# A change to a kernel

A Trainium2 kernel in raw Bass. Each change is traced through the code before it is run; then its result is given, and at the end why.

## The inputs

From the reference program:

~~~python
kernel_name = 'mk_audio_tower_d1_tok_audfeat1024_r4_675259'
~~~

The reference program's inputs, by name, type and shape:

~~~text
x: float32 [8, 750, 256]
L0_tok_W: float32 [256, 768]
L0_tok_b: float32 [256]
L0_attn_Wk: float32 [256, 256]
L0_attn_Wq: float32 [256, 256]
L0_attn_Wv: float32 [256, 256]
L0_attn_Wp: float32 [256, 256]
L0_attn_bp: float32 [256]
L0_ffn_w1: float32 [4, 256, 1024]
L0_ffn_b1: float32 [4, 1024]
L0_ffn_w2: float32 [4, 1024, 256]
L0_ffn_b2: float32 [4, 256]
L0_ffn_wr: float32 [256, 4]
L0_ffn_br: float32 [4]
~~~

## The kernel

This version passes the check below. Parts that the changes do not touch are left out, as marked.

~~~python
import numpy as np
import concourse.bass as bass
import concourse.mybir as mybir
from contextlib import ExitStack
fp32, fp32r, bf16 = mybir.dt.float32, mybir.dt.float32r, mybir.dt.bfloat16
i32, u32 = mybir.dt.int32, mybir.dt.uint32
ALU = mybir.AluOpType
ACT = mybir.ActivationFunctionType
AX = mybir.AxisListType
NB, T_IN, D = 8, 750, 256
SHIFTS = (0, 3, 6)
T = T_IN - SHIFTS[-1]
NT = 6
TT = T // NT
HALF = T // 2
NH, DH = 16, 16
NG, HG = 4, 4
KC = D // 128
EPS = 1e-5
NEG = -1.0e30
NE, TOP, H = 4, 2, 1024
NM = H // 128
DA = D + NE
XW = D + 8
CAP = NB * T + 384
BIG = 1 << 20
GATE_STEPS, PLACE_STEPS = 15, 11
assert TT * NT == T and TT <= 128 and HALF <= 512
NPART = 3
K_PARTS = (0, 1, 2, 0, 1, 0)
Q_PARTS = (2, 1, 0, 1, 0, 0)
assert sorted(zip(K_PARTS, Q_PARTS)) == [(k, q) for k in range(NPART) for q in range(NPART) if k + q < NPART]
ROWS = DH * len(K_PARTS)
HM = 128 // DH
MX = ([(5, h, 1, s * HALF, HALF) for h in range(HG) for s in range(2)]
      + [(4, h, 1, s * 310, 310) for h in range(HG) for s in range(2)]
      + [(i, h, 1, 0, (i + 1) * TT) for i in (3, 2) for h in range(HG)]
      + [(1, h, 2, 0, 2 * TT) for h in (0, 2)]
      + [(0, 0, 4, 0, TT)])
ST = ([[(0, h, s * HALF, HALF)] for h in range(HG) for s in range(2)]
      + [[(1, h, TT + s * 310, 310)] for h in range(HG) for s in range(2)]
      + [[(2, h, 2 * TT, 4 * TT)] for h in range(HG)]
      + [[(3, h, 3 * TT, 3 * TT), (5, h, 5 * TT, TT)] for h in range(HG)]
      + [[(4, h, 4 * TT, 2 * TT), (4, h + 1, 4 * TT, 2 * TT)] for h in (0, 2)])
NMX, NST = len(MX), len(ST)
MXB, STB, PAB = 2, 2, 2
assert (NG * NMX) % MXB == 0 and (NG * NST) % STB == 0
PV_ORDER = (0, 1, 2, 3, 5, 4)
PV_AFTER = (8, 16, 20, 24, 24, 26)
LEAD = 12
PV_LAG = 4
PB = 3
def part_at(n, t):
    return t if n // 2 % 2 == 0 else NPART - 1 - t
def later(value):
    return not isinstance(value, int) or value > 0
def mx_events(first, last):
    for u in range(first, last):
        yield "mx", u
        g, k = divmod(u, NMX)
        if g and k in (1, 3, 4):
            yield {1: "mx_row", 3: "mx_turn", 4: "mx_neg"}[k], g - 1
def front_events():
    yield "x_load", 0
    for p in range(2 * KC):
        yield "x", p
    for i in range(NT):
        yield "tok", i
    yield "x_load", 1
    yield "norm", 0
    for i in range(NT):
        yield "xn", i
    for n in range(4):
        yield "turn", n
    for p in range(3):
        yield "bias", p
    yield "h1_store", 0
    for m in range(KC):
        for n in range(4):
            yield "qk", 4 * m + n
        yield "load_stack", 2 * m
        yield "load_stack", 2 * m + 1
    yield from mx_events(0, NMX + LEAD)
def pv_events(g):
    for o in range(NT):
        yield NST * g + PV_AFTER[o] + PV_LAG, ("pv", (g, o))
    yield NST * (g + 1) + PV_LAG + 1, ("pv_copy", g)
def body_events(first, last):
    beside = {}
    def put(s, *event):
        beside.setdefault(s, []).append(event)
    for g in range(-1 if not first else 0, NG):
        for s, event in pv_events(g):
            if 0 <= s < NG * NST:
                put(s, *event)
    for i in range(NT):
        put(5 + i, "v", i)
        if not last:
            put(11 + 2 * i, "tok", i)
        if not first:
            put(23 + 2 * i, "proj", i)
    if not first:
        put(6, "fold", -1)
        put(10, "recip", -1)
        put(11, "spread_out", -1)
        put(14, "spread_in", -1)
        put(20, "scale", -1)
        put(19, "late_stack", NG - 1)
        put(36, "norm2", 0)
        for i, s in enumerate((39, 40, 42, 43, 45, 46)):
            put(s, "scale2", i)
        put(41, "h2_store", 0)
        for p, s in enumerate((48, 49, 51, 52)):
            put(s, "gate", p)
        put(54, "count", 0)
        put(55, "place", 0)
        put(56, "place", 1)
        for i, s in enumerate((58, 61, 64, 67, 71, 74, 78, 81, 84, 88, 91, 95)):
            put(s, "scatter", i)
    for g, s in ((0, 45), (1, 60), (2, 86)):
        put(s, "fold", g)
    put(73, "recip", 0)
    put(75, "spread_out", 0)
    put(79, "spread_in", 0)
    put(90, "scale", 0)
    for n, (load, split, store) in enumerate(((2, 11, 17), (22, 28, 34), (47, 57, 63), (66, 76, 85))):
        put(load, "wload", n)
        put(split, "wsplit", n)
        put(store, "wstore", n)
    put(73, "res_load", 0)
    if not last:
        for p in range(2 * KC):
            put(2 + 2 * p, "x", p)
        put(22, "norm", 0)
        for i in range(NT):
            put(24 + 2 * i, "xn", i)
        for n, s in enumerate((30, 32, 35, 36)):
            put(s, "turn", n)
        for p, s in enumerate((35, 36, 37)):
            put(s, "bias", p)
        put(53, "h1_store", 0)
        for n in range(4):
            put(38 + 3 * n, "qk", n)
            put(59 + 3 * n, "qk", n + 4)
        put(51, "load_stack", 0)
        put(72, "load_stack", 1)
        put(83, "load_stack", 2)
        put(97, "x_load", 1)
    else:
        for s, kind in ((68, "mx_row"), (70, "mx_turn"), (72, "mx_neg")):
            put(s, kind, NG - 1)
        for m, s in enumerate(W2_SLOT):
            put(s, "w2_load", m)
    mx_at = NMX + LEAD
    mx_end = NG * NMX if last else NG * NMX + NMX + LEAD
    for s in range(NG * NST):
        want = min(NMX + LEAD + (s + 1) * NMX // NST, mx_end)
        g, k = divmod(s, NST)
        yield "st", s
        yield from mx_events(mx_at, want)
        mx_at = max(mx_at, want)
        for o in range(NT):
            if PV_AFTER[o] == k + 1:
                yield "mask", (g, o)
        yield from beside.get(s, ())
def bank_in_turn(events):
    held, turning = [], False
    for e in events:
        if turning and e[0] in ("v", "proj", "tok", "turn", "qk", "h1_store", "load_stack", "h2_store",
                                  "norm2", "scale2", "gate", "count", "place", "scatter"):
            held.append(e)
            continue
        yield e
        if e[0] == "mx_turn":
            turning = True
        if e[0] == "mx_neg":
            turning = False
            yield from held
            held = []
def tail_events():
    for s, event in sorted(pv_events(-1)):
        if s >= 0:
            yield event
    yield "fold", -1
    yield "prelude", 0
    for kind in ("recip", "spread_out", "spread_in", "scale"):
        yield kind, -1
    for i in range(NT):
        yield "proj", i
    yield "h2_store", 0
    yield "norm2", 0
    for i in range(NT):
        yield "scale2", i
    for p in range(4):
        yield "gate", p
    yield "count", 0
    yield "gelu", 0
    for p in range(2):
        yield "place", p
    yield "table", 0
    for i in range(TOP * NT):
        yield "scatter", i
HOLDERS = ("tok", "turn", "qk", "v", "proj", "count", "mx_turn")
def bank_table():
    table, used = {}, [0]
    def emit(events, b, a):
        for kind, n in events:
            if kind in HOLDERS:
                table[kind, b, a, n] = used[0] % PAB
                used[0] += 1
    over_batches(None, emit)
    return table
def over_batches(eng, emit):
    emit(front_events(), 0, 0)
    for b in range(NB):
        emit(bank_in_turn(body_events(b == 0, b == NB - 1)), b, b + 1)
    emit(tail_events(), NB, NB + 1)
TILE, TB = 384, 3
NTL = (TOP * NB * T + NE * (TILE - 1)) // TILE
NCH = NE * NM
BEHIND = 2
W1RUN = 2048
L1B, HFB, HPB, XGB = 4, 4, 4, 3
KMAX = -(-NB * T // TILE)
W2_SLOT = (46, 50, 54, 58, 76, 80, 96, 100)
def expert_events():
    yield "const", 0
    yield "const", 1
    yield "turn", (0, 0)
    yield "turn", (0, 1)
    for t in range(NTL):
        for s in range(NM):
            yield "l1", t * NM + s
            if t and s < BEHIND:
                yield "l2", t * NM + s - BEHIND
                if s == BEHIND - 1:
                    yield "y", t - 1
            if s >= BEHIND:
                yield "l2", t * NM + s - BEHIND
            if s == 0:
                yield "offset", t
                if t:
                    yield "offs", t - 1
            if t + 1 < NTL and s in (3, 5):
                yield "turn", (t + 1, s // 2 - 1)
    yield "offs", NTL - 1
    for s in range(BEHIND):
        yield "l2", NTL * NM + s - BEHIND
    yield "y", NTL - 1
def layer(nc, xT, tokWT, tokW, tokb, wkT, wqT, wvT, wpT, wp, bp, bcols, wr, br, wall, h1_s, qk_s, r_s, out, ws, xs, b1T, b2, base):
    with ExitStack() as es:
        memory = ExitStack()
        def sb(name, shape, dt=fp32):
            return memory.enter_context(nc.sbuf_tensor(name, shape, dt))
        def ps(name, shape):
            return memory.enter_context(nc.psum_tensor(name, shape, fp32))
        def keep(name, shape, dt=fp32):
            return es.enter_context(nc.sbuf_tensor(name, shape, dt))
        def keep_bank(name, shape):
            return es.enter_context(nc.psum_tensor(name, shape, fp32))
        tokw = [sb(f"tokw{p}", [128, 3 * KC, DA], fp32r) for p in range(2)]
        qkvw = [sb(f"qkvw{p}", [128, 3 * KC, D], fp32r) for p in range(2)]
        xraw = sb("xraw", [128, KC, T_IN])
        xp = [sb(f"xp{p}", [128, KC, T_IN], fp32r) for p in range(2)]
        xn = sb("xn", [TT, NT, D])
        xnT = [sb(f"xnT{p}", [128, KC, T], fp32r) for p in range(2)]
        h1 = sb("h1", [TT, NT, DA])
        parts = sb("parts", [128, PB, NPART, HALF], bf16)
        rest = sb("rest", [128, 2, HALF])
        tokb_row = sb("tokb_row", [TT, DA])
        wraw = sb("wraw", [128, 512])
        whi = sb("whi", [128, 512], fp32r)
        wlo = sb("wlo", [128, 512], fp32r)
        kst, qst = [], []
        for g in range(NG):
            kst.append(sb(f"kst{g}", [ROWS + NPART, HG, T], bf16))
            qst.append(sb(f"qst{g}", [ROWS + NPART, HG, T], bf16))
        projw = sb("projw", [128, KC, DA])
        bp_row = sb("bp_row", [TT, DA])
        ident = sb("ident", [128, 128])
        mask_row = sb("mask_row", [TT, T], bf16)
        unused = sb("unused", [TT, 2, 4 * TT], bf16)
        power = sb("power", [TT, NT])
        stats = sb("stats", [TT, NT, 6])
        mv = sb("mv", [TT, NT, 2])
        veps = sb("veps", [TT, NT])
        rstd = sb("rstd", [TT, NT])
        vaug = sb("vaug", [TT, NT, NH, DH + 1])
        mxp = sb("mxp", [TT, 2, HG * NT, 2])
        mxg = sb("mxg", [TT, HG * NT])
        negr = sb("negr", [HG * NT, TT])
        negp = sb("negp", [HG * NT, NPART, TT], bf16)
        prob = {0: sb("prob0", [128, HG, T]), 1: sb("prob1", [128, HG, T - TT]),
                2: sb("prob2", [TT, HG, 4 * TT]), 4: sb("prob4", [TT, HG, 2 * TT])}
        prob35 = sb("prob35", [TT, HG, 4 * TT])
        spare = sb("spare", [128, 4 * T])
        yT = spare[:, 0:2 * T].rearrange("p (c t) -> p c t", c=2)
        praw = spare[:, 2 * T:4 * T].rearrange("p (c t) -> p c t", c=2)
        sums = sb("sums", [2 * HG * NT, TT])
        invs = sb("invs", [2 * HG * NT, TT])
        invb = sb("invb", [128, T])
        res = sb("res", [TT, NT, DA])
        wr_sb = sb("wr_sb", [128, KC, NE])
        bcol = sb("bcol", [128, KC, 2])
        wr_sum = sb("wr_sum", [TT, NE])
        br_row = sb("br_row", [TT, NE])
        earlier = sb("earlier", [TT, TT], bf16)
        every = sb("every", [TT, TT], bf16)
        ones = sb("ones", [128, TT])
        before = sb("before", [TT, NE, NE])
        restart = sb("restart", [TT, NE, NT])
        xrow = sb("xrow", [TT, NT, XW])
        stats2 = sb("stats2", [TT, NT, 6])
        mv2 = sb("mv2", [TT, NT, 2])
        veps2 = sb("veps2", [TT, NT])
        rstd2 = sb("rstd2", [TT, NT])
        logit = sb("logit", [TT, NT, NE])
        above = sb("above", [TT, NT, NE, NE])
        level = sb("level", [TT, NT, NE, NE])
        rank = sb("rank", [TT, NT, NE])
        chosen = sb("chosen", [TT, NE, NT])
        upto = sb("upto", [TT, NE, NT])
        rowsum = sb("rowsum", [TT, NE], bf16)
        picked = sb("picked", [TT, NT, NE])
        spot = [sb(f"spot{k}", [TT, NT, NE]) for k in range(TOP)]
        total = sb("total", [TT, NT])
        margin = sb("margin", [TT, NT, NE])
        tanh = sb("tanh", [TT, NT, NE])
        pre = sb("pre", [TT, NE])
        place = sb("place", [TT, TOP, NT], i32)
        mxb = [ps(f"mxb{i}", [128, 512]) for i in range(MXB)]
        stb = [ps(f"stb{i}", [128, 512]) for i in range(STB)]
        pvb = ps("pvb", [128, 2, 512])
        pabs = [ps(f"pab{i}", [128, 512]) for i in range(PAB)]
        pab = pabs[0]
        bank_at = bank_table()
        memory.close()
        w2p = [keep(f"w2p{p}", [128, NE, NM, D], fp32r) for p in range(2)]
        w1s = [keep("w1s0", [128, 2, KC, H], fp32r)]
        yo = keep("yo", [128, 2, TB, D])
        b1c = keep("b1c", [128, NCH])
        gb1 = keep("gb1", [128, NCH])
        gb1p = [keep(f"gb1p{p}", [128, NCH], fp32r) for p in range(2)]
        b2row = keep("b2row", [128, NE, D])
        crow = keep("crow", [128, NE, D])
        csum = keep("csum", [128, D])
        dall = keep("dall", [128, NE, D])
        ident2 = keep("ident2", [128, 128])
        padrow = keep("padrow", [128, TB, XW])
        acc = keep("acc", [128, TB, D])
        ecap = keep("ecap", [1, NE])
        eidx = keep("eidx", [1, NE])
        steps = keep("steps", [1, KMAX])
        tidx = keep("tidx", [1, NTL])
        one4 = keep("one4", [1, NE])
        cnt = keep("cnt", [1, NE])
        over = keep("over", [1, NE, KMAX])
        tiles_of = keep("tiles_of", [1, NE])
        upto_of = keep("upto_of", [1, NE])
        prev_of = keep("prev_of", [1, NE])
        past = keep("past", [1, NTL, NE - 1])
        owner = keep("owner", [1, NTL])
        rows = keep("rows", [1, NTL, NE])
        mine = keep("mine", [1, NTL, NE])
        table = keep("table", [1, 2 * NTL + NE], i32)
        w1s.append(keep("w1s1", [128, 2, KC, H], fp32r))
        xg = keep("xg", [128, XGB, TB, XW])
        x2T = [keep(f"x2T{p}", [128, 2, KC, TILE], fp32r) for p in range(2)]
        gcol = keep("gcol", [128, 2, TB])
        hf = keep("hf", [128, HFB, TILE])
        hp = [keep(f"hp{p}", [128, HPB, TILE], fp32r) for p in range(2)]
        offs = keep("offs", [128, 2, TB, D])
        rb = keep_bank("rb", [128, 512])
        l1b = [keep_bank(f"l1b{i}", [128, 512]) for i in range(L1B)]
        yb = [keep_bank(f"yb{i}", [128, 512]) for i in range(TB)]
        def sem(name):
            return es.enter_context(nc.semaphore(name))
        w_loaded, w_top, w_split = sem("w_loaded"), sem("w_top"), sem("w_split")
        rows_loaded, zeroed, consts = sem("rows_loaded"), sem("zeroed"), sem("consts")
        x_loaded, x_top, x_split = sem("x_loaded"), sem("x_top"), sem("x_split")
        tok_full, tok_evac, bn_done, aggr_done = sem("tok_full"), sem("tok_evac"), sem("bn_done"), sem("aggr_done")
        veps_ready, rstd_ready, xn_ready = sem("veps_ready"), sem("rstd_ready"), sem("xn_ready")
        h1_bias, h1_stored = sem("h1_bias"), sem("h1_stored")
        turn_full, turn_top, turn_evac = sem("turn_full"), sem("turn_top"), sem("turn_evac")
# ... lines 385 to 417 left out
        TABLE_STEPS = 15
        def owner_of(eng, t):
            return eng.value_load(table[0:1, NTL + t:NTL + t + 1], min_val=0, max_val=NE - 1)
        def row_ids(t):
            return [xg[:, t % XGB, i, D:D + 1].bitcast(u32) for i in range(TB)]
# ... lines 423 to 428 left out
        def _(sp):
            sp.dma_start(tok_stage[:, :, 0:D], tokWT.rearrange("(c p) d -> p c d", p=128)).then_inc(w_loaded, 16)
            for n, w in enumerate((wkT, wqT, wvT)):
                sp.dma_start(qkv_stage[:, KC * n:KC * n + KC, :], w.rearrange("(c p) d -> p c d", p=128)).then_inc(w_loaded, 16)
            sp.dma_start(tokb_row[:, 0:D], tokb.partition_broadcast(TT)).then_inc(rows_loaded, 16)
# ... lines 434 to 440 left out
            def emit(events, b, a):
                for kind, n in events:
                    if kind == "qk":
                        sp.wait_ge(qk_low, a * 8 + n + 1)
                        sp.dma_start(qk_s[a, n // 2 % 2, n // 4, :, :, :, n % 2 * HALF:(n % 2 + 1) * HALF]
                                     .rearrange("t r h c -> (r h) t c"),
                                     parts[:, (a * 8 + n) % PB, :, :]).then_inc(parts_stored[(a * 8 + n) % PB], 16)
                    if kind in ("load_stack", "late_stack"):
                        to = a if kind == "load_stack" else b
                        for i in range(PB):
                            sp.wait_ge(parts_stored[i], 16 * ((to * 8 + n // 2 * 4 + 3 - i) // PB + 1))
# ... lines 452 to 459 left out
                    if kind == "fold":
# ... lines 461 to 470 left out
                        for h in range(HG):
                            sp.dma_start(yT[DH * (row + h):DH * (row + h + 1), n % NG // 2, :],
                                         praw[2 * DH * h:2 * DH * h + DH, n % 2, :]).then_inc(folded[n % 2], 16)
                    if kind == "spread_out":
                        sp.wait_ge(inv_ready, 2 * b + n + 1)
                        sp.dma_start(r_s[:, :], invs[:, :]).then_inc(inv_stored, 16)
                    if kind == "spread_in":
                        sp.wait_ge(inv_stored, 16 * (2 * b + n + 1))
                        if later(2 * b + n):
                            sp.wait_ge(scaled, 2 * b + n)
                        sp.dma_start(invb[:, :], r_s.rearrange("(h i) q -> h (i q)", i=NT).unsqueeze(1)
                                     .broadcast_to([2 * HG, DH, T])).then_inc(invb_loaded, 16)
                    if kind == "mx_neg":
                        sp.wait_ge(neg_split, b * (4 * NG) + 4 * (n + 1))
                        for t in range(NPART):
# ... lines 486 to 516 left out
        def _(pool):
# ... lines 518 to 544 left out
            def emit(events, b, a):
                for kind, n in events:
# ... lines 547 to 561 left out
                    if kind == "bias":
# ... lines 563 to 566 left out
                        pool.tensor_tensor(h1[:, 2 * n:2 * n + 2, :], h1[:, 2 * n:2 * n + 2, :],
                                           bp_row[:, :].unsqueeze(1).broadcast_to([TT, 2, DA]), ALU.add).then_inc(h1_bias, 1)
                    if kind == "norm2":
                        pool.wait_ge(veps2_ready, b)
                        pool.tensor_tensor(rstd2[:, :], veps2[:, :], power[:, :], ALU.pow).then_inc(rstd2_ready, 1)
                    if kind == "scatter":
# ... lines 573 to 576 left out
                        pool.indirect_dma_start(
                            out=xs, out_offset=bass.IndirectOffsetOnAxis(ap=place[:, k, i:i + 1].bitcast(u32), axis=0),
                            in_=xrow[:, i, :], in_offset=None, bounds_check=NE * CAP - 1).then_inc(scattered, 16)
                    if kind == "mask":
# ... lines 581 to 587 left out
                        pool.affine_select(out=edge, in_=edge, compare_op=ALU.is_ge, fill=0.0, base=0,
                                           pattern=[[0, HG], [1, TT]], channel_multiplier=-1).then_inc(mask_done, 1)
                    if kind == "scale":
                        pool.wait_ge(invb_loaded, 16 * (2 * b + n + 1))
                        pool.tensor_tensor(yT[:, n % 2, :], yT[:, n % 2, :], invb[:, :], ALU.mult).then_inc(scaled, 1)
                    if kind == "wsplit":
# ... lines 594 to 598 left out
                        pool.tensor_tensor(wlo[:, :], wraw[:, :], whi[:, :].bitcast(fp32), ALU.subtract).then_inc(wlo_ready, 1)
                    if kind == "qk":
                        pool.wait_ge(qk_evac, a * 8 + n + 1)
                        pool.tensor_copy(parts[:, (a * 8 + n) % PB, part_at(n, 1), :], rest[:, n % 2, :]).then_inc(qk_mid, 1)
# ... lines 603 to 627 left out
        def _(act):
# ... lines 629 to 633 left out
            def emit(events, b, a):
                for kind, n in events:
                    held, at = {"place": ("count", 0), "mx_neg": ("mx_turn", n)}.get(kind, (kind, n))
                    if held in HOLDERS:
                        pab = pabs[bank_at[held, b, a, at]]
                    if kind == "st":
# ... lines 640 to 651 left out
                        else:
                            dst = prob[j][0:TT, h, q0 - TT * j:q0 - TT * j + w]
                        act.activation(dst, src, ACT.Exp, scale=DH ** -0.5).then_inc(exp_done, 1)
                    if kind == "x_load" and a + n < NB:
                        if a + n:
                            act.wait_ge(x_split, (a + n) * KC)
                        for c in range(KC):
                            act.dma_start(xraw[:, c, :], xT[a + n, 128 * c:128 * c + 128, :]).then_inc(x_loaded, 16)
                    if kind == "h1_store":
                        act.wait_ge(h1_bias, 3 * a + 3)
                        act.dma_start(h1_s[a].rearrange("(i p) d -> p i d", p=TT), h1[:, :, :]).then_inc(h1_stored, 16)
                    if kind == "res_load":
                        if later(b):
                            act.wait_ge(h2_stored, b * 16)
# ... lines 666 to 668 left out
                        act.dma_start(res[:, :, :], h1_s[b].rearrange("(i p) d -> p i d", p=TT)).then_inc(res_loaded, 16)
                    if kind == "h2_store":
                        act.wait_ge(proj_evac, b * NT)
                        act.dma_start(out[b - 1].rearrange("(i p) d -> p i d", p=TT), res[:, :, 0:D]).then_inc(h2_stored, 16)
# ... lines 673 to 676 left out
                    if kind == "wstore":
                        act.wait_ge(wlo_ready, b * 4 + n + 1)
                        for w, half in enumerate((whi, wlo)):
                            act.dma_start(ws[b, :, w, 512 * n:512 * n + 512], half[:, :].bitcast(fp32)).then_inc(wsplit_stored, 16)
                    if kind == "pv_copy":
# ... lines 682 to 693 left out
                    if kind == "turn":
                        act.wait_ge(turn_full, a * 4 + n + 1)
                        c, half = n % 2, n // 2
                        act.activation(xnT[0][:, c, half * HALF:(half + 1) * HALF], pab[:, 0:HALF], ACT.Copy).then_inc(turn_top, 1)
                    if kind == "qk":
                        act.wait_ge(qk_full, a * 8 + n + 1)
                        if a * 8 + n >= PB:
                            act.wait_ge(parts_stored[(a * 8 + n) % PB], 16 * ((a * 8 + n) // PB))
                        act.activation(parts[:, (a * 8 + n) % PB, part_at(n, 0), :], pab[:, 0:HALF], ACT.Copy).then_inc(qk_top, 1)
                    if kind == "count":
                        act.wait_ge(gate_step, (b - 1) * GATE_STEPS + 13)
                        if later(b - 1):
                            act.wait_ge(place_step, (b - 1) * PLACE_STEPS)
                        act.activation(tanh[:, :, :], margin[:, :, :], ACT.Tanh, scale=0.5).then_inc(tanh_ready, 1)
                    if kind == "prelude":
                        act.dma_start(b1c[:, :], b1T).then_inc(small_loaded, 16)
# ... lines 710 to 715 left out
        def _(dve):
# ... lines 717 to 732 left out
            def emit(events, b, a):
                for kind, n in events:
                    held, at = {"place": ("count", 0), "mx_neg": ("mx_turn", n)}.get(kind, (kind, n))
                    if held in HOLDERS:
                        pab = pabs[bank_at[held, b, a, at]]
                    if kind == "tok":
# ... lines 739 to 744 left out
                        if n == NT - 1:
# ... lines 746 to 749 left out
                            dve.tensor_scalar(veps[:, :], mv[:, :, 1], EPS, None, ALU.add).then_inc(veps_ready, 1)
                    if kind == "xn":
                        if n == 0:
                            dve.wait_ge(rstd_ready, a + 1)
                            if later(a):
                                dve.wait_ge(turn_full, a * 4)
                        dve.tensor_scalar(xn[:, n, :], h1[:, n, 0:D], mv[:, n, 0:1], rstd[:, n:n + 1],
                                          ALU.subtract, ALU.mult).then_inc(xn_ready, 1)
                    if kind == "turn":
                        dve.wait_ge(turn_top, a * 4 + n + 1)
                        c, half = n % 2, n // 2
                        dve.tensor_tensor(xnT[1][:, c, half * HALF:(half + 1) * HALF], pab[:, 0:HALF],
                                          xnT[0][:, c, half * HALF:(half + 1) * HALF].bitcast(fp32),
                                          ALU.subtract).then_inc(turn_evac, 1)
                    if kind == "qk":
                        dve.wait_ge(qk_top, a * 8 + n + 1)
                        if later(a * 8 + n - 1):
# ... lines 767 to 769 left out
                    if kind == "mx":
# ... lines 771 to 775 left out
                        for e in range(heads):
                            src = mxb[n % MXB][0:TT, e * w:(e + 1) * w]
                            top = mxp[:, n // NMX % 2, (h + e) * NT + i, slot:slot + 1]
                            if k0 + w == (i + 1) * TT:
                                done = dve.tensor_tensor_reduce(out=unused[:, n % 2, e * w:(e + 1) * w], in0=src, in1=mask_row[:, T - w:T], scale=1.0,
                                                                scalar=-3.0e38, op0=ALU.add, op1=ALU.max, accum_out=top)
                            else:
                                done = dve.tensor_reduce(top, src, AX.X, ALU.max)
                        done.then_inc(mx_red, 1)
                    if kind == "mx_row":
                        dve.wait_ge(mx_red, b * (NG * NMX) + (n + 1) * NMX)
                        if later(b * NG + n):
                            dve.wait_ge(max_full, b * NG + n)
                        dve.tensor_reduce(mxg[:, :], mxp[:, n % 2, :, :], AX.X, ALU.max).then_inc(row_max, 1)
                    if kind == "mx_neg":
                        at = b * (4 * NG) + 4 * n
                        dve.wait_ge(max_full, b * NG + n + 1)
# ... lines 793 to 801 left out
                        dve.tensor_tensor(negp[:, 2, :], negr[:, :], negp[:, 1, :], ALU.subtract).then_inc(neg_split, 1)
                    if kind == "recip":
                        for i in range(2):
                            dve.wait_ge(folded[i], 16 * (HG + 1) * (2 * b + n + 1))
                        if later(2 * b + n):
                            dve.wait_ge(inv_stored, 16 * (2 * b + n))
                        dve.reciprocal(invs[:, :], sums[:, :]).then_inc(inv_ready, 1)
                    if kind == "proj":
                        dve.wait_ge(proj_full, b * NT + (n + 1 - NT))
                        if n == 0:
# ... lines 812 to 814 left out
                        dve.bn_stats(stats2[:, n, :], res[:, n, 0:D]).then_inc(bn2_done, 1)
                    if kind == "norm2":
                        dve.wait_ge(bn2_done, b * NT)
                        for i in range(NT):
# ... lines 819 to 828 left out
                    if kind == "gate":
# ... lines 830 to 862 left out
                        if n == 3:
# ... lines 864 to 869 left out
                            dve.tensor_tensor_scan(upto[:, :, :].rearrange("p e i -> p (e i)"), restart[:, :, :].rearrange("p e i -> p (e i)"),
                                                   chosen[:, :, :].rearrange("p e i -> p (e i)"), 0.0, ALU.mult, ALU.add
                                                   ).then_inc(gate_step, 1)
                    if kind == "place":
                        g = (b - 1) * PLACE_STEPS
                        small = [TT, NT, NE]
# ... lines 876 to 886 left out
                        if n == 1:
# ... lines 888 to 891 left out
                            for k in range(TOP):
                                with nc.allow_low_precision(reason="whole numbers below 2**24"):
                                    dve.tensor_reduce(place[:, k, :], spot[k][:, :, :], AX.X, ALU.add).then_inc(place_step, 1)
                            dve.wait_ge(tanh_ready, b)
                            dve.tensor_scalar(tanh[:, :, :], tanh[:, :, :], 0.5, 0.5, ALU.mult, ALU.add).then_inc(place_step, 1)
# ... lines 897 to 935 left out
        def _(pe):
# ... lines 937 to 957 left out
            def take_bank(pab, by, value):
                k = pabs.index(pab)
                if bank_by[k] is not None:
                    pe.wait_ge(*bank_by[k])
                bank_by[k] = (by, value)
            def split_product(out, lhs, rhs):
                steps = [(c, x, w) for c in range(len(lhs[0])) for x, w in ((0, 0), (0, 1), (1, 0))]
                for n, (c, x, w) in enumerate(steps):
                    done = nc.tensor.matmul(out, lhs[x][c], rhs[w][c], start=(n == 0), stop=(n == len(steps) - 1))
                return done
            def emit(events, b, a):
                for kind, n in events:
                    held, at = {"place": ("count", 0), "mx_neg": ("mx_turn", n)}.get(kind, (kind, n))
                    if held in HOLDERS:
                        pab = pabs[bank_at[held, b, a, at]]
# ... lines 973 to 979 left out
                    if kind == "turn":
# ... lines 981 to 983 left out
                        for i in range(3):
                            done = nc.tensor.transpose(pab[:, TT * i:TT * i + TT], xn[:, 3 * half + i, 128 * c:128 * c + 128],
                                                       ident[0:TT, 0:TT])
                        done.then_inc(turn_full, 1)
                    if kind == "qk":
                        m, which, half = n // 4, n // 2 % 2, n % 2
                        pe.wait_ge(turn_evac, a * 4 + 2 * half + 2)
# ... lines 991 to 995 left out
                    if kind == "v":
                        pe.wait_ge(turn_evac, b * 4 + 4)
                        take_bank(pab, v_evac, b * NT + n + 1)
                        split_product(pab[0:TT, 0:D],
                                      [[xnT[p][:, c, TT * n:TT * n + TT] for c in range(KC)] for p in range(2)],
                                      [[qkvw[p][:, 2 * KC + c, :] for c in range(KC)] for p in range(2)]).then_inc(v_full, 1)
                    if kind == "proj":
                        if n == 0:
                            pe.wait_ge(scaled, 2 * b)
# ... lines 1005 to 1008 left out
                        done.then_inc(proj_full, 1)
                    if kind == "count":
                        pe.wait_ge(gate_step, (b - 1) * GATE_STEPS + 14)
                        take_bank(pab, place_step, (b - 1) * PLACE_STEPS + 2)
                        nc.tensor.matmul(pab[0:TT, 0:NE], earlier[:, :], rowsum[:, :], start=True, stop=True)
                        nc.tensor.matmul(pab[0:TT, NE:2 * NE], every[:, :], rowsum[:, :], start=True, stop=True).then_inc(count_full, 1)
                    if kind == "mx":
# ... lines 1016 to 1025 left out
                        done.then_inc(mx_full, 1)
                    if kind == "mx_turn":
                        pe.wait_ge(row_max, b * NG + n + 1)
                        take_bank(pab, neg_split, b * (4 * NG) + 4 * n + 2)
# ... lines 1030 to 1082 left out
        def _(pool):
            rows_out = out.rearrange("b t d -> (b t) d")
            pool.wait_ge(h2_stored, NB * 16)
            for t in range(NTL):
                pool.wait_ge(xg_loaded[t % XGB], 16 * (t // XGB + 1))
                if t:
                    pool.wait_ge(out_stored, t * TB * 16)
                for i, ids in enumerate(row_ids(t)):
                    pool.indirect_dma_start(out=acc[:, i, :], out_offset=None, in_=rows_out,
                                            in_offset=bass.IndirectOffsetOnAxis(ap=ids, axis=0),
                                            bounds_check=NB * T - 1, oob_is_err=False).then_inc(acc_loaded[i], 16)
                for i in range(TB):
                    pool.wait_ge(acc_loaded[i], (t + 1) * 16)
                    pool.wait_ge(y_evac, t * TB + i + 1)
                    pool.tensor_tensor(acc[:, i, :], acc[:, i, :], yo[:, t % 2, i, :], ALU.add).then_inc(acc_added, 1)
                for i, ids in enumerate(row_ids(t)):
                    pool.wait_ge(acc_added, t * TB + i + 1)
                    pool.indirect_dma_start(out=rows_out, out_offset=bass.IndirectOffsetOnAxis(ap=ids, axis=0),
# ... lines 1101 to 1104 left out
        def _(act):
            owners = {}
            for kind, n in expert_events():
# ... lines 1108 to 1116 left out
                if kind == "offs":
# ... lines 1118 to 1122 left out
                    for i in range(TB):
                        act.activation(offs[:, n % 2, i, :], dall[:, bass.ds(owners[n], 1), :], ACT.Copy,
                                       scale=gcol[:, n % 2, i:i + 1]).then_inc(offs_ready, 1)
                if kind == "turn":
                    t, c = n
# ... lines 1128 to 1183 left out
        def _(pe):
            pe.wait_ge(table_step, TABLE_STEPS)
            owners = {}
            for kind, n in expert_events():
# ... lines 1188 to 1214 left out
                if kind == "l1":
# ... lines 1216 to 1222 left out
                    passes = [(c, x, w) for c in range(KC) for w, x in ((0, 0), (0, 1), (1, 0))]
                    for k, (c, x, w) in enumerate(passes):
                        done = nc.tensor.matmul(l1b[n % L1B][:, 0:TILE], w1s[t % 2][:, w, c, 128 * m:128 * m + 128],
                                                x2T[x][:, t % 2, c, :], start=(k == 0), stop=(k == len(passes) - 1))
# ... lines 1227 to 1242 left out
def program(nc, x, tok_WT, tok_W, tok_b, WkT, WqT, WvT, WpT, Wp, bp, bcols, wr, br, wall, b1T, b2, out):
    h1_s = nc.dram_tensor("h1_s", [NB, T, DA], fp32, kind="Internal").ap()
    r_s = nc.dram_tensor("r_s", [2 * HG * NT, TT], fp32, kind="Internal").ap()
    qk_s = nc.dram_tensor("qk_s", [NB, 2, KC, NPART, DH, HM, T], bf16, kind="Internal").ap()
    ws = nc.dram_tensor("ws", [2 * NE, 128, 2, KC * H], fp32, kind="Internal").ap()
    xs = nc.dram_tensor("xs", [NE * CAP, XW], fp32, kind="Internal").ap()
    with ExitStack() as es:
        base = es.enter_context(nc.sbuf_tensor("base", [TT, NE], fp32))
        layer(nc, x, tok_WT, tok_W, tok_b, WkT, WqT, WvT, WpT, Wp, bp, bcols, wr, br, wall,
              h1_s, qk_s, r_s, out, ws, xs, b1T, b2, base)
def kernel(x, L0_tok_W, L0_tok_b, L0_attn_Wk, L0_attn_Wq, L0_attn_Wv, L0_attn_Wp, L0_attn_bp,
# ... lines 1254 to 1269 left out
    args = [nc.dram_tensor(name, a.shape, mybir.dt.from_np(a.dtype), kind="ExternalInput").ap()
            for name, a in arrays.items()]
    out = nc.dram_tensor("out", (NB, T, D), fp32, kind="ExternalOutput").ap()
# ... lines 1273 to 1275 left out
~~~

## The check

Each version is built for the chip and then run in the instruction-level simulator with its race detector on. The run must end, and the outputs must be finite and agree with the reference within bounds. A version can fail by a data race, a semaphore race, a deadlock, NaN or inf, wrong values, a read of memory that it has not written, or a refusal by the build. The simulator fills memory that was never written with NaN and refuses most reads of bytes that still belong to an earlier tile. The race detector takes semaphore waits and drains, with what follows from them, as order. Queue order serves between TensorE's matmuls and transposes, except in the row-tile case below; on another engine it does not order a compute instruction's write after an earlier compute instruction's read, whatever the distance. It also counts as data races, when nothing orders them, two engines on one PSUM bank and 32-partition quadrant, reads included; two matmuls from different row tiles of one tiling mode into one bank and quadrant; and two Pool instructions in which different Q7 cores both read or both write the same 16 partitions, the cores being counted from each operand's start partition. A wait on an engine's compute instruction covers its earlier compute instructions. Most reads of SBUF or PSUM bytes last written under another tensor's name are refused, padding included.

## Change 1, to the kernel above

~~~diff
--- before.py
+++ after.py
@@ -98,53 +98,53 @@
         if not last:
             put(11 + 2 * i, "tok", i)
         if not first:
-            put(23 + 2 * i, "proj", i)
+            put(37 + 2 * i, "proj", i)
     if not first:
+        put(1, "scale", -2)
         put(6, "fold", -1)
         put(10, "recip", -1)
         put(11, "spread_out", -1)
         put(14, "spread_in", -1)
-        put(20, "scale", -1)
+        put(22, "scale", -1)
         put(19, "late_stack", NG - 1)
-        put(36, "norm2", 0)
-        for i, s in enumerate((39, 40, 42, 43, 45, 46)):
+        put(50, "norm2", 0)
+        for i, s in enumerate((52, 53, 55, 56, 58, 59)):
             put(s, "scale2", i)
-        put(41, "h2_store", 0)
-        for p, s in enumerate((48, 49, 51, 52)):
+        put(54, "h2_store", 0)
+        for p, s in enumerate((61, 62, 64, 65)):
             put(s, "gate", p)
-        put(54, "count", 0)
-        put(55, "place", 0)
-        put(56, "place", 1)
-        for i, s in enumerate((58, 61, 64, 67, 71, 74, 78, 81, 84, 88, 91, 95)):
+        put(68, "count", 0)
+        put(70, "place", 0)
+        put(71, "place", 1)
+        for i, s in enumerate((73, 75, 78, 80, 83, 86, 88, 91, 94, 96, 99, 102)):
             put(s, "scatter", i)
-    for g, s in ((0, 45), (1, 60), (2, 86)):
+    for g, s in ((0, 50), (1, 60), (2, 86)):
         put(s, "fold", g)
-    put(73, "recip", 0)
-    put(75, "spread_out", 0)
-    put(79, "spread_in", 0)
-    put(90, "scale", 0)
-    for n, (load, split, store) in enumerate(((2, 11, 17), (22, 28, 34), (47, 57, 63), (66, 76, 85))):
+    put(67, "recip", 0)
+    put(68, "spread_out", 0)
+    put(75, "spread_in", 0)
+    for n, (load, split, store) in enumerate(((2, 11, 17), (22, 28, 34), (47, 57, 63), (66, 72, 88))):
         put(load, "wload", n)
         put(split, "wsplit", n)
         put(store, "wstore", n)
-    put(73, "res_load", 0)
+    put(77, "res_load", 0)
     if not last:
         for p in range(2 * KC):
             put(2 + 2 * p, "x", p)
         put(22, "norm", 0)
         for i in range(NT):
-            put(24 + 2 * i, "xn", i)
-        for n, s in enumerate((30, 32, 35, 36)):
+            put(24 + i, "xn", i)
+        for n, s in enumerate((27, 28, 30, 31)):
             put(s, "turn", n)
-        for p, s in enumerate((35, 36, 37)):
+        for p, s in enumerate((29, 30, 31)):
             put(s, "bias", p)
-        put(53, "h1_store", 0)
+        put(41, "h1_store", 0)
         for n in range(4):
-            put(38 + 3 * n, "qk", n)
-            put(59 + 3 * n, "qk", n + 4)
-        put(51, "load_stack", 0)
+            put(33 + 3 * n, "qk", n)
+            put(66 + 3 * n, "qk", n + 4)
+        put(48, "load_stack", 0)
         put(72, "load_stack", 1)
-        put(83, "load_stack", 2)
+        put(84, "load_stack", 2)
         put(97, "x_load", 1)
     else:
         for s, kind in ((68, "mx_row"), (70, "mx_turn"), (72, "mx_neg")):
@@ -181,6 +181,7 @@
     for s, event in sorted(pv_events(-1)):
         if s >= 0:
             yield event
+    yield "scale", -2
     yield "fold", -1
     yield "prelude", 0
     for kind in ("recip", "spread_out", "spread_in", "scale"):
~~~

### Trace

1. The hunks, in order.
   - `proj` moves from slots 23..33 to 37..47 (`yT`, pab banks, `res`).
   - `scale` 0 leaves slot 90 and becomes `scale` -2 at slot 1 of the next body. `scale` -1 moves from 20 to 22 (`yT`, `invb`, `scaled`).
   - `norm2`, `scale2`, `h2_store` and `gate` move about 13 slots later. `count` moves from 54 to 68, and `place` from 55/56 to 70/71. The scatters run at 73..102.
   - `fold` 0 moves to 50, `recip` 0 to 67, `spread_out` 0 to 68 and `spread_in` 0 to 75. The last `wsplit`/`wstore` move to 72/88, and `res_load` to 77.
   - `xn` runs at 24..29, `turn` at 27, 28, 30, 31, `bias` at 29..31 and `h1_store` at 41. `qk` runs at 33..42 and 66..75, and `load_stack` 0 and 2 at 48 and 84.
   - The tail gains `scale` -2 before `fold` -1.

2. Index of the moved scale. In body b+1, n = -2 gives 2(b+1)-2 = 2b, the index of the old `scale` 0 in body b. `n % 2` is 0, so `yT[:, 0, :]` is unchanged. `spread_in` -1 in body b waits `scaled` >= 2b-1, which `scale` -2 supplies from slot 1 before slot 14. `proj` waits `scaled` >= 2b, supplied by slot 22 before slot 37. Body 0 omits it and the tail adds it with b = 8. The counts close.

3. Does `invb` or `yT` get overwritten early? `spread_in` waits on `scaled`, so `invb` is safe. `fold` 0 at 50 stands after the last `proj` at 47, but its waits are left out. `pv_copy` 0 stands at 26+5 = 31 and `pv_copy` 2 at 83, so `fold` 0 at 50 lies between the write and the reuse of praw half 0.

4. `r_s` in DRAM: what orders `spread_out` -1 (slot 11) after the read by `spread_in` 0 (slot 75 of the body before)? Among printed lines only `pool.wait_ge(invb_loaded, ...)` in `scale` waits on that read's own semaphore. Formerly the wait at slot 90 stood ahead of the Pool masks at 93..103. If pv waits on those masks, that led through `pv_copy`, `fold` -1 and `recip` -1 to `spread_out`. Now it stands at slot 1, behind all group 3 masks. `spread_out` itself waits only on `inv_ready`. As to the one SP queue, the Trainium skill's DMA page says DMAs are not ordered across the 16 engines and names the completion semaphore as the ordering.

5. Step 4 is not yet a certainty. A Pool increment in slots 2..8, from the `x` events, could still reach DVE before `recip` -1 at 10. The engine of `x` and the waits of `fold` (461-470) are left out. The race is therefore possible, at body 1 slot 11, and remains open.

6. The xn and turn move. `turn` 0 at 27 transposes xn 0..2, written at 24..26. `turn` 2 at 30 uses xn 3..5, written at 27..29. `bias` 0, 1, 2 at 29, 30, 31 touch rows 0-1, 2-3, 4-5 after their xn events. Each producer precedes its consumer in the common event order. `h1_store` waits `h1_bias` >= 3a+3 and follows at 41.

7. Stacks. `qk` 0..3 at 33, 36, 39, 42 precede `load_stack` 0 at 48, and `qk` 7 at 75 precedes `load_stack` 2 at 84. Group 0 is last read at slot 25. The next batch's mx units start at u = 108, near slot 67. No order is inverted.

8. Gate, count and place. `gate` 3 is at 65 and `count` at 68. Does anything fall between `count` and `place`? NMX = 8+8+8+2+1 = 27, NST = 26, and `want = 39 + (s+1)*27//26`.
   - s = 69: 1890//26 = 72, want = 111, so u = 111 is not yet emitted.
   - s = 70: 1917//26 = 73, want = 112, so u = 111 is emitted. divmod(111, 27) = (4, 3), which yields `mx_turn` 3.
   - s = 71: 1944//26 = 74, want = 113. u = 112 has k = 4, which yields `mx_neg` 3.

   The mx events of a slot come before its `beside` events. In middle bodies `mx_turn` 3 therefore precedes `place` 0 at slot 70. `bank_in_turn` lists "place" among the held kinds, so both place events are emitted only after `mx_neg` at 71.

9. Which bank does `mx_turn` 3 take? `bank_table` numbers holders modulo PAB = 2. From slot 68 the holders are `count`, `qk` 5 (66+3 = 69) and `mx_turn` 3 (70). No proj, tok, turn or v stands there, since those end by 47. With `count` on bank k, `qk` 5 gets 1-k and `mx_turn` 3 gets k again.

10. Is that reuse harmless? At `count`, PE records `take_bank(pab, place_step, (b - 1) * PLACE_STEPS + 2)`. At `mx_turn`, `take_bank` runs `pe.wait_ge(*bank_by[k])`. In body 1 that is `place_step` >= 2. `place_step` is 0 there, because no place event has run. PE stops at this wait before its transposes.

11. Who could release PE? `place` is in the DVE stream, after `mx_neg` 3. `mx_neg` begins with `dve.wait_ge(max_full, b * NG + n + 1)`, which is 8 in body 1. The line raising `max_full` is partly left out, but `mx_row` and `mx_neg` use it as the count of `mx_turn` results, which PE has not reached. ACT's tanh for `count` raises only `tanh_ready`, and the printed `place_step` increments are DVE's. The cycle is: PE `mx_turn` needs `place`, `place` stands behind DVE `mx_neg`, and `mx_neg` needs PE `mx_turn`.

12. Did the old slots avoid this? `count` 54 and `place` 55/56 lay clear of the turn window 70..71 and of u = 84 at slot 44, so the pair was never split. In the last body the explicit `put(70, "mx_turn")` is appended after `put(70, "place", 0)`, so place comes first there. Bodies 1..6 carry the cycle.

13. Remaining places. `res_load` at 77 follows `scale2` at 59 and `h2_store` at 54. The scatters end at 102, ahead of the next `scale2` at 52. No new operand, engine or allocation appears, so there is no space or legality question.

14. Ranking. The `r_s` write is met earlier, at body 1 slot 11, but its lack of order depends on unseen lines. The bank cycle at body 1 slots 70-71 follows from the event arithmetic, `take_bank` and the hold list on every schedule. The forecast is a hang of PE and DVE in body 1, with a data race on `r_s` as the main alternative.

Verdict before the run: it deadlocks (chance of passing: 4 in 100).

### Result

The version deadlocked.

~~~text
DeadlockException: Deadlock detected!
simulate(): machine quiescent with 41 timeline(s) still parked — deadlock:
  core 0 I-12054: parked on SemWait { wait: SyncWait { sync_type: semaphore, id: 173, ant_name: Some("place_step"), wait_mode: sem_ge_imm, wait_value: Some(2), wait_reg: None }, receive_overhead_ns: 29 }
  core 0 I-1396: parked on SemWait { wait: SyncWait { sync_type: semaphore, id: 140, ant_name: Some("exp_done"), wait_mode: sem_ge_imm, wait_value: Some(176), wait_reg: None }, receive_overhead_ns: 35 }
  core 0 I-273: parked on SemWait { wait: SyncWait { sync_type: semaphore, id: 137, ant_name: Some("neg_split"), wait_mode: sem_ge_imm, wait_value: Some(32), wait_reg: None }, receive_overhead_ns: 0 }
[cut]
~~~

## Trying a fix

Steps 8 to 11 found it. In body 1, `place_step` 2 is PE's wait from `take_bank`. `neg_split` 32 = 16 + 4*4 is SP's wait in `mx_neg` 3. `exp_done` 176 = 104 + 72 likely belongs to Pool's mask at slot 71. The list is cut. Step 4's unordered `r_s` write is mended too.

~~~diff
--- before.py
+++ after.py
@@ -114,7 +114,7 @@
         for p, s in enumerate((61, 62, 64, 65)):
             put(s, "gate", p)
-        put(68, "count", 0)
-        put(70, "place", 0)
-        put(71, "place", 1)
+        put(66, "count", 0)
+        put(67, "place", 0)
+        put(68, "place", 1)
         for i, s in enumerate((73, 75, 78, 80, 83, 86, 88, 91, 94, 96, 99, 102)):
             put(s, "scatter", i)
@@ -475,4 +475,6 @@
                     if kind == "spread_out":
                         sp.wait_ge(inv_ready, 2 * b + n + 1)
+                        if later(2 * b + n):
+                            sp.wait_ge(invb_loaded, 16 * (2 * b + n))
                         sp.dma_start(r_s[:, :], invs[:, :]).then_inc(inv_stored, 16)
                     if kind == "spread_in":
~~~

Both place events now precede `mx_turn` 3 at slot 70 and `qk` 5 at 69, which reuses the bank of `count`; `qk` 4 takes the other one. `gate` 3 at 65 still comes first. The added wait counts exactly the earlier `spread_in` loads, already issued on SP, so it closes the `r_s` order without a cycle. The remaining risk is a hidden race behind left-out waits of the other moved events. Chance of passing: 82 in 100.

The patched version passed the check.

The run confirms that the patched version passes; it was not run on a chip. `count` and `place` at 66 to 68 cure the cycle. The moves of these three events are partly given up. "Step 4's unordered `r_s` write" states as fact what step 5 left open: that hunk guesses at left-out lines, may add order not needed, and was not tested alone. SP now holds each `spread_out` after the first until the earlier load lands.

## Why change 1 failed

The rule comes from `take_bank` and `bank_in_turn`: a bank's next user waits for its release, and that release must not be queued behind the same user. Before the change `count` at 54 and `place` at 55 and 56 lay clear of every turn window, so no turn came between them. The waits are real semaphores, so a chip would hang too (not run).

The trace in hindsight. Steps 8 to 11 decided it. Step 12 is incomplete on the last body: "so place comes first there" speaks of `place` 0 and holds for it only. `place` 1 at 71 is held until `mx_neg` at 72 in the last body. That body also has no `qk` 5: `mx_turn` follows `count` directly and takes the other bank.

Step 11 rested on the left-out line that raises `max_full`. The doubt of steps 4 and 5 about `r_s` rested on left-out lines. The deadlocked run had reached body 1 past slot 11 and its message names no race. The patched version adds an explicit wait there, so its pass does not show whether the order was missing.

To carry over. When events move in a static schedule with rotating PSUM banks and a hold list, recompute the bank table around each hold window, and check that no bank taken inside it is released by an event that the window holds back.
